# Token-major key staging in the preparation of attention B: two SBUF buffers, a ScalarE evacuation of the raw keys, and the semaphores around them

A Trainium2 kernel in raw Bass, reviewed for correctness before it was run.

## The reference

~~~python
import numpy as np
import jax
import jax.numpy as jnp
def _softmax(x, axis=-1):
    return jax.nn.softmax(x, axis=axis)
def _gelu(x):
    return jax.nn.gelu(x, approximate=True)
def _silu(x):
    return jax.nn.silu(x)
def _sigmoid(x):
    return jax.nn.sigmoid(x)
def _layernorm(x, axis=-1, eps=1e-05):
    m = jnp.mean(x, axis=axis, keepdims=True)
    v = jnp.var(x, axis=axis, keepdims=True)
    return (x - m) / jnp.sqrt(v + eps)
def _scatter_add(tgt, idx, src, axis=0):
    return tgt.at[idx].add(src)
def _segment_sum(src, seg, n):
    return jax.ops.segment_sum(src, seg, n)
kernel_name = 'mk_hybrid_d1_jaxref_r4_f2c84c'
def setup_inputs(seed: int=0):
    np.random.seed(seed)
    _w = jnp.asarray
    def _L0_attn_a_setup():
        import jax, jax.numpy as jnp
        import numpy as np
        D_MODEL = 256
        NUM_HEADS = 16
        BATCH = 2
        SEQ = 512
        def _trunc_normal(key, shape, std):
            return jax.random.truncated_normal(key, -3.0, 3.0, shape, dtype=jnp.float32) * std
        key = jax.random.key(seed)
        kx, kq, kk, kv, ko = jax.random.split(key, 5)
        std = (2.0 / (D_MODEL + D_MODEL)) ** 0.5
        return {'X': jax.random.normal(kx, (BATCH, SEQ, D_MODEL), dtype=jnp.float32), 'q_proj': _trunc_normal(kq, (D_MODEL, D_MODEL), std), 'k_proj': _trunc_normal(kk, (D_MODEL, D_MODEL), std), 'v_proj': _trunc_normal(kv, (D_MODEL, D_MODEL), std), 'o_proj': _trunc_normal(ko, (D_MODEL, D_MODEL), std)}
    _L0_attn_a_in = _L0_attn_a_setup()
    def _L0_attn_b_setup():
        import math
        import jax, jax.numpy as jnp
        import numpy as np
        EXP_SCALING = 10.0
        KEY_SCALE_MAX = math.log(2 ** 16 - 1)
        key = jax.random.key(seed)
        ks = jax.random.split(key, 5)
        B, T, C, nh = (2, 512, 256, 16)
        x = jax.random.normal(ks[0], (B, T, C), dtype=jnp.float32)
        W_k = jax.random.normal(ks[1], (C, C), dtype=jnp.float32) * 0.02
        W_v = jax.random.normal(ks[2], (C, C), dtype=jnp.float32) * 0.02
        W_c = jax.random.normal(ks[3], (C, C), dtype=jnp.float32) * 0.02
        leaky_key_beta = (jnp.linspace(0.5, 5.0, nh).reshape(1, nh, 1, 1) / EXP_SCALING).astype(jnp.float32)
        key_scale = jnp.ones((1, nh, 1, 1), jnp.float32) / EXP_SCALING
        v_coef = jax.random.uniform(ks[4], (1, nh, 1, 1), dtype=jnp.float32)
        val_scale = jnp.full((1, nh, 1, 1), -0.5 / EXP_SCALING, jnp.float32)
        return dict(x=x, W_k=W_k, W_v=W_v, W_c=W_c, leaky_key_beta=leaky_key_beta, key_scale=key_scale, v_coef=v_coef, val_scale=val_scale)
    _L0_attn_b_in = _L0_attn_b_setup()
    def _L0_ffn_setup():
        import jax, jax.numpy as jnp
        import numpy as np
        DIM = 256
        def _reference_tuple_inner(x, W_r, W_k, W_v, mu_r, mu_k):
            B, T, C = x.shape
            x_prev = jnp.concatenate([jnp.zeros((B, 1, C), x.dtype), x[:, :-1, :]], axis=1)
            xr = mu_r * x + (1.0 - mu_r) * x_prev
            xk = mu_k * x + (1.0 - mu_k) * x_prev
            r = jax.nn.sigmoid(jnp.einsum('btc,dc->btd', xr, W_r))
            k = jnp.einsum('btc,dc->btd', xk, W_k)
            k_act = jnp.square(jax.nn.relu(k))
            out = r * jnp.einsum('btc,dc->btd', k_act, W_v)
            new_state = x[:, -1, :]
            return (out, new_state)
        key = jax.random.key(seed)
        ks = jax.random.split(key, 6)
        B, T, C = (8, 512, DIM)
        x = jax.random.normal(ks[0], (B, T, C), dtype=jnp.float32)
        s = 1.0 / np.sqrt(C)
        W_r = jax.random.uniform(ks[1], (C, C), jnp.float32, -s, s)
        W_k = jax.random.uniform(ks[2], (C, C), jnp.float32, -s, s)
        W_v = jax.random.uniform(ks[3], (C, C), jnp.float32, -s, s)
        mu_r = jax.random.uniform(ks[4], (C,), jnp.float32)
        mu_k = jax.random.uniform(ks[5], (C,), jnp.float32)
        return {'x': x, 'W_r': W_r, 'W_k': W_k, 'W_v': W_v, 'mu_r': mu_r, 'mu_k': mu_k}
    _L0_ffn_in = _L0_ffn_setup()
    _d = {'L0_attn_a_X': _L0_attn_a_in['X'], 'L0_attn_a_q_proj': _L0_attn_a_in['q_proj'], 'L0_attn_a_k_proj': _L0_attn_a_in['k_proj'], 'L0_attn_a_v_proj': _L0_attn_a_in['v_proj'], 'L0_attn_a_o_proj': _L0_attn_a_in['o_proj'], 'L0_attn_b_W_k': _L0_attn_b_in['W_k'], 'L0_attn_b_W_v': _L0_attn_b_in['W_v'], 'L0_attn_b_W_c': _L0_attn_b_in['W_c'], 'L0_attn_b_leaky_key_beta': _L0_attn_b_in['leaky_key_beta'], 'L0_attn_b_key_scale': _L0_attn_b_in['key_scale'], 'L0_attn_b_v_coef': _L0_attn_b_in['v_coef'], 'L0_attn_b_val_scale': _L0_attn_b_in['val_scale'], 'L0_ffn_W_r': _L0_ffn_in['W_r'], 'L0_ffn_W_k': _L0_ffn_in['W_k'], 'L0_ffn_W_v': _L0_ffn_in['W_v'], 'L0_ffn_mu_r': _L0_ffn_in['mu_r'], 'L0_ffn_mu_k': _L0_ffn_in['mu_k']}
    _x0 = _d['L0_attn_a_X']
    _d['L0_attn_a_X'] = jax.random.normal(jax.random.fold_in(jax.random.key(seed), 1), (4, 2048, 256), dtype=_x0.dtype)
    del _x0
    return _d
def reference(L0_attn_a_X, L0_attn_a_q_proj, L0_attn_a_k_proj, L0_attn_a_v_proj, L0_attn_a_o_proj, L0_attn_b_W_k, L0_attn_b_W_v, L0_attn_b_W_c, L0_attn_b_leaky_key_beta, L0_attn_b_key_scale, L0_attn_b_v_coef, L0_attn_b_val_scale, L0_ffn_W_r, L0_ffn_W_k, L0_ffn_W_v, L0_ffn_mu_r, L0_ffn_mu_k):
    def _L0_attn_a_ref(X, q_proj, k_proj, v_proj, o_proj):
        import jax, jax.numpy as jnp
        import numpy as np
        D_MODEL = 256
        NUM_HEADS = 16
        BATCH = 2
        SEQ = 512
        def _trunc_normal(key, shape, std):
            return jax.random.truncated_normal(key, -3.0, 3.0, shape, dtype=jnp.float32) * std
        B, S, D = X.shape
        H = NUM_HEADS
        d_k = D // H
        q_w = q_proj.reshape(H, d_k, D)
        k_w = k_proj.reshape(H, d_k, D)
        v_w = v_proj.reshape(H, d_k, D)
        o_w = o_proj.reshape(D, H, d_k).transpose(1, 0, 2)
        q = jnp.einsum('hkd,bsd->bhsk', q_w, X)
        k = jnp.einsum('hkd,bsd->bhsk', k_w, X)
        v = jnp.einsum('hkd,bsd->bhsk', v_w, X)
        scale = 1.0 / jnp.sqrt(jnp.asarray(d_k, dtype=X.dtype))
        scores = jnp.einsum('bhqk,bhsk->bhqs', q, k) * scale
        causal = jnp.tril(jnp.ones((S, S), dtype=bool))
        scores = jnp.where(causal, scores, jnp.asarray(-jnp.inf, dtype=scores.dtype))
        attn = jax.nn.softmax(scores, axis=-1)
        attn_out = jnp.einsum('bhqs,bhsk->bhqk', attn, v)
        return jnp.einsum('hdv,bhsv->bsd', o_w, attn_out)
    def _L0_attn_b_ref(x, W_k, W_v, W_c, leaky_key_beta, key_scale, v_coef, val_scale):
        import math
        import jax, jax.numpy as jnp
        import numpy as np
        EXP_SCALING = 10.0
        KEY_SCALE_MAX = math.log(2 ** 16 - 1)
        B, T, C = x.shape
        nh = leaky_key_beta.shape[1]
        hs = C // nh
        k = (x @ W_k.T).reshape(B, T, nh, hs).transpose(0, 2, 1, 3)
        t = jnp.arange(T)
        dec = t[:, None] - t[None, :]
        causal = dec >= 0
        dec_f = jnp.where(causal, dec, 0).astype(x.dtype)
        beta = jnp.abs(leaky_key_beta).reshape(nh, 1, 1) * EXP_SCALING
        coef = jnp.where(causal[None], jnp.exp(-dec_f[None] * beta), 0.0)
        k = jnp.einsum('hij,bhjd->bhid', coef, k)
        k = k / (jnp.linalg.norm(k, axis=-1, keepdims=True) + 1e-10)
        k = k * jnp.exp(jnp.minimum(EXP_SCALING * key_scale, KEY_SCALE_MAX))
        v = (x @ W_v.T).reshape(B, T, nh, hs).transpose(0, 2, 1, 3)
        v_shift = jnp.concatenate([v[:, :, 1:], jnp.zeros_like(v[:, :, :1])], axis=2)
        v = (1.0 - v_coef) * v_shift + v_coef * v
        v = v / (jnp.linalg.norm(v, axis=-1, keepdims=True) + 1e-10)
        v = v * jnp.exp(EXP_SCALING * val_scale)
        q = k[:, :, 1:]
        att = jnp.einsum('bhqd,bhkd->bhqk', q, k)
        mask = t[None, :] <= t[:T - 1, None]
        att = jnp.where(mask[None, None], att, -jnp.inf)
        att = jax.nn.softmax(att, axis=-1)
        y1 = jnp.einsum('bhqk,bhkd->bhqd', att, v)
        y = jnp.concatenate([jnp.zeros_like(y1[:, :, :1]), y1], axis=2)
        y = y.transpose(0, 2, 1, 3).reshape(B, T, C)
        return y @ W_c.T
    def _L0_ffn_ref(x, W_r, W_k, W_v, mu_r, mu_k):
        import jax, jax.numpy as jnp
        import numpy as np
        DIM = 256
        def _reference_tuple_inner(x, W_r, W_k, W_v, mu_r, mu_k):
            B, T, C = x.shape
            x_prev = jnp.concatenate([jnp.zeros((B, 1, C), x.dtype), x[:, :-1, :]], axis=1)
            xr = mu_r * x + (1.0 - mu_r) * x_prev
            xk = mu_k * x + (1.0 - mu_k) * x_prev
            r = jax.nn.sigmoid(jnp.einsum('btc,dc->btd', xr, W_r))
            k = jnp.einsum('btc,dc->btd', xk, W_k)
            k_act = jnp.square(jax.nn.relu(k))
            out = r * jnp.einsum('btc,dc->btd', k_act, W_v)
            new_state = x[:, -1, :]
            return (out, new_state)
        return _reference_tuple_inner(x, W_r, W_k, W_v, mu_r, mu_k)[0]
    x = L0_attn_a_X
    x = x + _L0_attn_a_ref(_layernorm(x, axis=-1), L0_attn_a_q_proj, L0_attn_a_k_proj, L0_attn_a_v_proj, L0_attn_a_o_proj)
    x = x + _L0_ffn_ref(_layernorm(x, axis=-1), L0_ffn_W_r, L0_ffn_W_k, L0_ffn_W_v, L0_ffn_mu_r, L0_ffn_mu_k)
    x = x + _L0_attn_b_ref(_layernorm(x, axis=-1), L0_attn_b_W_k, L0_attn_b_W_v, L0_attn_b_W_c, L0_attn_b_leaky_key_beta, L0_attn_b_key_scale, L0_attn_b_v_coef, L0_attn_b_val_scale)
    x = x + _L0_ffn_ref(_layernorm(x, axis=-1), L0_ffn_W_r, L0_ffn_W_k, L0_ffn_W_v, L0_ffn_mu_r, L0_ffn_mu_k)
    return x
_drawn_inputs = setup_inputs
def setup_inputs(seed=0):
    import zlib
    import numpy as np
    out = dict(_drawn_inputs(seed))
    spreads = {'L0_attn_b_key_scale': (0.10000000149011612, 0.6),
     'L0_attn_b_val_scale': (-0.05000000074505806, 0.6)}
    factors = {'L0_attn_b_W_k': 5.495,
     'L0_attn_b_W_v': 4.756,
     'L0_attn_b_W_c': 4.783,
     'L0_attn_b_leaky_key_beta': 64.0,
     'L0_attn_b_v_coef': 8.0,
     'L0_ffn_mu_r': 3.248}
    for name, (base, spread) in spreads.items():
        noise = np.random.default_rng([zlib.crc32(name.encode()), seed]).standard_normal(out[name].shape)
        drawn = base * np.exp(spread * noise) if base else spread * noise
        out[name] = jnp.asarray(drawn.astype(out[name].dtype))
    for name, factor in factors.items():
        out[name] = (out[name] * factor).astype(out[name].dtype)
    return out
~~~

## The kernel before

This version passed the check below.

Parts that the change does not touch are left out, as marked.

~~~python
from contextlib import ExitStack
import concourse.bass as bass
from concourse import mybir
F32 = mybir.dt.float32
BF16 = mybir.dt.bfloat16
I32 = mybir.dt.int32
ACT = mybir.ActivationFunctionType
ALU = mybir.AluOpType
AX_X = mybir.AxisListType.X
P = 128
B, S, D, H = 4, 2048, 256, 16
DK = D // H
KT = D // P
NT = S // P
CH = 512
NCH = S // CH
TB = CH // P
HG = 4
NHG = H // HG
HS = 32
EPS = 1e-5
NORM_EPS = 1e-10
SCALE = {"A": DK ** -0.5, "B": 1.0}
EXP_SCALING = 10.0
KEY_SCALE_MAX = 11.090339630053647
SAFE = 64.0
NEG = -1.0e30
FLOOR = -1.0e20
K_PART = (0, 1, 2, 0, 1, 0)
Q_PART = (0, 0, 0, 1, 1, 2)
PART_RUNS = ((0, 0, 0, 3), (0, 3, 0, 2), (0, 5, 0, 1), (1, 0, 0, 1), (1, 1, 0, 1), (1, 2, 0, 2), (1, 4, 1, 2))
assert all((K_PART, Q_PART)[_s][_r:_r + _n] == tuple(range(_p, _p + _n)) for _s, _r, _p, _n in PART_RUNS)
MROW = DK * len(K_PART)
KROWS = MROW + 3
RSQRT_MAGIC = 0x5F3759DF
WQ, WK, WV, WO, FR, FK, FV, BK, BV, BC = range(10)
# ... lines 37 to 50 left out
GB = 2
NS_BUF = 3
NP_BUF = 6
BANKS = score_banks()
GROUPS = [BANKS[0:1], BANKS[1:2]] + [BANKS[i:i + GB] for i in range(2, len(BANKS), GB)]
NG = len(GROUPS)
GROUP_END = [sum(len(grp) for grp in GROUPS[:g + 1]) for g in range(NG)]
BANK_AT = [(g, n) for g, grp in enumerate(GROUPS) for n in range(len(grp))]
DIAG = [[(g, grp[0][-1][5], len(grp[0])) for g, grp in enumerate(GROUPS) if grp[0][0][0] == qc and grp[0][0][1] >= TB * qc]
        for qc in range(NCH)]
DIAG_GROUPS = [g for groups in DIAG for g, _, _ in groups]
ND = len(DIAG_GROUPS)
# ... lines 63 to 76 left out
VALUE_SETS = value_sets()
LAST_GROUP = [max(BANK_AT[i][0] for st, _, _ in VALUE_SETS for i, u in st if u[0] == qc) for qc in range(NCH)]
TURN_GROUP = [g + 4 for g in LAST_GROUP]
LOADS = len(PART_RUNS) + 2
FIRST_LOADS = [LOADS] + [len(PART_RUNS)] * (NCH - 1)
assert NG % NS_BUF == 0 and 2 * NG % NP_BUF == 0
MAX_GB = 2
MAX_BUF = NS_BUF * GB // MAX_GB
assert MAX_GB == GB
MAX_PIECES = []
# ... lines 87 to 91 left out
NMP = len(MAX_PIECES)
FIRST_O = [LAST_GROUP[NCH - 2] + 6, LAST_GROUP[NCH - 2] + 9]
FIRST_PROJ = [LAST_GROUP[NCH - 2] + 12, LAST_GROUP[NCH - 2] + 14]
FIRST_LN = [LAST_GROUP[NCH - 2] + 24, LAST_GROUP[NCH - 2] + 27]
FIRST_BANK = 6 + NCH % 2
assert FIRST_LN[1] + 2 < NG
DVE_STEPS = 1024
def hybrid_kernel(nc, t, out):
    with ExitStack() as ctx:
        def sb(name, shape, dt=F32):
            return ctx.enter_context(nc.sbuf_tensor(name, shape, dt))
        def sem(name):
            return ctx.enter_context(nc.semaphore(name))
        part_d = {"A": nc.dram_tensor("part_a", (2, 3 * DK, H, S), BF16, kind="Internal").ap(),
                  "B": nc.dram_tensor("part_b", (1, 3 * DK, H, S), BF16, kind="Internal").ap()}
        rows_d = nc.dram_tensor("max_rows", (2, 3, HG * S), BF16, kind="Internal").ap()
# ... lines 108 to 110 left out
        v_all = sb("v_all", [P, NT, D])
        o_tok = sb("o_tok", [P, NT, D])
        stage = sb("stage", [P, 4, HG * S], BF16)
        v_st = sb("v_st", [P, 2, NT, HG, HS])
        probs = sb("probs", [P, NP_BUF, GB * CH])
        last_parts = sb("last_parts", [P, 2, 3, CH], BF16)
        o_ev = sb("o_ev", [P, 2, CH])
        ident = sb("ident", [P, P])
        ident_b = sb("ident_b", [P, P], BF16)
        mask_qk = {a: sb(f"mask_qk_{a}", [P, P], BF16) for a in "AB"}
# ... lines 121 to 131 left out
        ln_mv = sb("ln_mv", [P, TB, 2])
        nw_v = sb("nw_v", [P, P])
        nw_y = sb("nw_y", [P, P])
        v_fac = sb("v_fac", [P, 2, TB * H])
# ... lines 136 to 149 left out
            return ap.bitcast(F32)
        low = f32_view(stage[:, 0:2, :].rearrange("p a n -> p (a n)"))
        high = f32_view(stage[:, 2:4, :].rearrange("p a n -> p (a n)"))
        def low_buf(i):
            return low[:, i * 1024:(i + 1) * 1024]
        xnt = [low_buf(i).rearrange("p (t d) -> p t d", t=TB) for i in range(2)]
        x_r = low_buf(2).rearrange("p (k n) -> p k n", k=KT)
        first_oT = x_r
        x_k = low_buf(3).rearrange("p (k n) -> p k n", k=KT)
        k_act = low_buf(4).rearrange("p (k n) -> p k n", k=KT)
        r_gate = low_buf(5).rearrange("p (t d) -> p t d", t=TB)
        x_diff = low_buf(6).rearrange("p (k n) -> p k n", k=KT)
        xn3T = low_buf(7).rearrange("p (k n) -> p k n", k=KT)
        kT = high[:, 0:KT * S].rearrange("p (k n) -> p k n", k=KT)
        vT = high[:, KT * S:2 * KT * S].rearrange("p (k n) -> p k n", k=KT)
        w_nat = high[:, 0:10 * 512].rearrange("p (w m d) -> p w m d", w=10, m=KT)
        xnt_a = [o_tok[:, TB * i:TB * (i + 1), :] for i in range(2)]
        sq_k, sq_v = (o_tok[:, TB * i:TB * (i + 1), :].rearrange("p t d -> p (t d)") for i in range(2))
        kn_tok = o_tok[:, 2 * TB:3 * TB, :]
        v_mix = o_tok[:, 3 * TB:4 * TB, :].rearrange("p t d -> p (t d)").rearrange("p (k n) -> p k n", k=KT)
        pf = probs[:, :, :].rearrange("p a n -> p (a n)")
        parts = [pf[:, at:at + 768].bitcast(BF16).rearrange("p (r n) -> p r n", r=3) for at in (0, 768)]
        parts += [last_parts[:, i] for i in range(2)]
        oT = pf[:, 1536:2560].rearrange("p (k n) -> p k n", k=KT)
        v_diff = oT
        sq_b = [pf[:, 3072 + i * 256:3328 + i * 256].bitcast(BF16) for i in range(4)]
        rest = [pf[:, 4096 + i * CH:4096 + (i + 1) * CH] for i in range(2)]
        ps = ctx.enter_context(nc.psum_tensor("ps", [P, 8, CH], F32))
        def bank2(i):
            return ps[:, i:i + 2, :].rearrange("p a n -> p (a n)")
        def ffn_bank(p, c):
            return 6 if p == 1 and c + 1 < NCH else 2
        def tok_bank(bk0, tb):
            return ps[:, bk0 + tb // 2, (tb % 2) * D:(tb % 2 + 1) * D]
        s_w = [sem(f"weight_loaded{i}") for i in range(10)]
        s_par = sem("params_loaded")
        s_rows_set = sem("max_rows_set")
# ... lines 187 to 230 left out
        s_kact = sem("k_squared")
        s_fv = sem("ffn_in_psum")
        s_gated = sem("ffn_gated")
        s_x2 = sem("ffn_residual")
        s_kb = sem("b_keys_in_psum")
        s_kraw = sem("b_keys_copied")
        s_vb = sem("b_values_in_psum")
        s_vraw = sem("b_values_copied")
        s_scan = sem("b_keys_decayed")
        s_vd = sem("b_value_difference")
        s_vm = sem("b_values_mixed")
        s_kt = sem("b_keys_token_major")
        s_vt = sem("b_values_token_major")
        s_sqk = sem("b_key_squares")
        s_sqv = sem("b_value_squares")
        s_kn = sem("b_keys_normed")
        s_vall = sem("b_values_normed")
        s_vtok = sem("b_values_in_place")
        s_vfac = sem("b_value_factors")
        s_knT = sem("b_keys_channel_major")
        s_hB = sem("b_key_high_part")
        s_r1B = sem("b_key_rest")
        s_midB = sem("b_key_mid_part")
        s_lowB = sem("b_key_low_part")
        s_partsB = [sem(f"b_key_stored{i}") for i in range(4)]
        s_out = [sem(f"out_stored{c}") for c in range(NCH)]
        s_held = sem("wait_passed")
        att = {}
        for a in "AB":
            att[a] = {n: sem(f"{n}_{a}") for n in (
                "kq0", "kq1", *(f"kq_first{c}" for c in range(NCH)), "scores", "probs", "p_free", "vst",
                "masked", "o_ev", "o_T", "o_free", "o_step", "mx_scores", "mx_used", "mx_col", "mx_T", "mx_step", "mx_row",
                "mx_dma")}
        def held(eng):
            eng.sem_inc(s_held, 1)
        def at_most(value, high):
            return nc.s_assert_within(value, 0, high, skip_runtime_bounds_check_because="the branch excludes the last pass")
        block = ctx.enter_context(nc.Block())
        @block.sync
        def _(sp):
# ... lines 271 to 290 left out
            def load_parts(a, u, hg, cols, done):
                for side, r, part, n in PART_RUNS:
                    src = part_d[a][(1 - side) if a == "A" else 0, part * DK:(part + n) * DK,
                                    bass.ds(hg * HG, HG), cols]
                    dst = stage[r * DK:(r + n) * DK, 2 * u + side, :].rearrange("e (j n) -> e j n", j=HG)[:, :, cols]
                    sp.dma_start(dst, src).then_inc(att[a][done], 16)
            def load_rows(a, u, done):
                for side in range(2):
                    sp.dma_start(stage[MROW:KROWS, 2 * u + side, :], rows_d[side]).then_inc(att[a][done], 16)
            def load_group(a, u, hg, inst):
                sp.wait_ge(att[a]["p_free"], (inst + 1) * NG)
# ... lines 302 to 320 left out
            def attend(a, b):
                with sp.Fori(0, NHG // 2) as g:
# ... lines 323 to 326 left out
                    with sp.If(g < NHG // 2 - 1):
                        load_group(a, 0, at_most(g * 2 + 2, NHG - 1), inst + 2)
            def store_part(a, side, m, i, c, done):
                for r in range(3):
                    sp.dma_start(part_d[a][side, r * DK:(r + 1) * DK, m * (H // KT):(m + 1) * (H // KT),
# ... lines 332 to 336 left out
            with sp.Fori(0, B) as b:
                load_rows("A", 0, "kq_first0")
                for c in range(NCH):
                    for i in range(4):
                        sp.wait_ge(s_low, (b * NCH + c) * 4 + i + 1)
                        store_part("A", i % 2, i // 2, i, c, s_parts[i])
                        if i == (1 if c + 1 == NCH else 3):
                            for side in range(2):
                                sp.wait_ge(s_parts[side], (b * NCH + c + 1) * 48)
                            load_parts("A", 0, 0, slice(c * CH, (c + 1) * CH), f"kq_first{c}")
                for i in range(4):
# ... lines 348 to 378 left out
        def _(pool):
            steps = [0]
            def step(ins):
                steps[0] += 1
                ins.then_inc(s_pool, 1)
            def settle():
                pool.wait_ge(s_pool, steps[0])
            step(pool.memset(ident[:, :], 0.0))
# ... lines 387 to 438 left out
            def mix(b, p):
                for c in range(NCH):
# ... lines 441 to 448 left out
                    pool.wait_ge(s_relu, f + 1)
                    pool.tensor_tensor(k_act, k_act, k_act, ALU.mult).then_inc(s_kact, 1)
            with pool.Fori(0, B) as b:
                def low_keys(c):
# ... lines 453 to 474 left out
                for c in range(NCH):
# ... lines 476 to 481 left out
                    pool.tensor_tensor(v_chunk, v_chunk, v_fac[:, c % 2, :].unsqueeze(2)
                                       .to_broadcast([P, TB * H, DK]), ALU.mult).then_inc(s_vall, 1)
                    if c >= 1:
                        low_keys(c - 1)
# ... lines 486 to 492 left out
        def _(act):
            for i in range(10):
                act.wait_ge(s_wt_ps, i + 1)
                nc.scalar.copy(wT[:, i].rearrange("p k n -> p (k n)"), ps[:, i % 8, :]).then_inc(s_wt, 1)
            act.wait_ge(s_par, 6 * 16)
            nc.scalar.activation(head_col[:, 0:1], head_col[:, 0:1], ACT.Abs).then_inc(s_hp, 1)
# ... lines 499 to 502 left out
            def channel_major(dst, pair, ready, want, done):
                act.wait_ge(ready, want)
                nc.scalar.copy(dst, ps[:, pair:pair + 2, :]).then_inc(done, 1)
            def mid_part(rest_ready, base, i, buf, done):
                act.wait_ge(rest_ready, base + i + 1)
                nc.scalar.copy(parts[buf][:, 1, :], rest[i % 2]).then_inc(done, 1)
            def ln_copy(kind, n, pair, dst):
                channel_major(dst, pair, s_lnT[kind], n + 1, s_lnC[kind])
            def first_copy(b, p, gi):
# ... lines 512 to 514 left out
                if gi == FIRST_O[0]:
                    act.wait_ge(s_first_oT, n + 1)
                    nc.scalar.copy(first_oT[:, 0, :], src).then_inc(s_first_oC, 1)
                elif gi == FIRST_O[1]:
                    act.wait_ge(s_oTp, f + 1)
                    nc.scalar.copy(first_oT[:, 1, :], src).then_inc(s_oTc, 1)
                elif gi == FIRST_LN[0]:
                    act.wait_ge(s_first_lnT, n + 1)
                    nc.scalar.copy(xnT[:, 0, 1:1 + CH], src).then_inc(s_first_lnC, 1)
                else:
                    act.wait_ge(s_lnT["ffn"], f + 1)
                    nc.scalar.copy(xnT[:, 1, 1:1 + CH], src).then_inc(s_lnC["ffn"], 1)
            def attend(a, b, g, left_used):
                sm = att[a]
                for u in range(2):
                    inst = b * NHG + g * 2 + u
                    for gi, grp in enumerate(GROUPS):
                        if u == 0 and gi == NP_BUF - 2:
                            act.wait_ge(*left_used)
                        if gi in DIAG_GROUPS:
                            act.wait_ge(sm["masked"], inst * ND + DIAG_GROUPS.index(gi) + 1)
                        else:
                            act.wait_ge(sm["scores"], inst * NG + gi + 1)
                        act.wait_ge(sm["p_free"], P_FREE_0 + inst * NG + gi + 1 - NP_BUF)
                        w = len(grp) * CH
                        nc.scalar.activation(
                            probs[:, (u * NG + gi) % NP_BUF, 0:w],
                            ps[:, GB * (gi % NS_BUF):GB * (gi % NS_BUF) + len(grp), :].rearrange("p a n -> p (a n)"),
                            ACT.Exp, scale=SCALE[a]).then_inc(sm["probs"], 1)
                        if u == 1 and gi - 2 in FIRST_O + FIRST_LN:
                            with act.If(g > NHG // 2 - 2):
                                first_copy(b, "AB".index(a), gi - 2)
            def b_squares(b, c):
                act.wait_ge(s_kt, b * NCH + c + 1)
                nc.scalar.activation(sq_k, bank2(0), ACT.Square).then_inc(s_sqk, 1)
                act.wait_ge(s_vt, b * NCH + c + 1)
                nc.scalar.activation(sq_v, bank2(2), ACT.Square).then_inc(s_sqv, 1)
                nc.scalar.copy(v_all[:, TB * c:TB * (c + 1), :].rearrange("p t d -> p (t d)"),
                               bank2(2)).then_inc(s_vtok, 1)
            def mix(b, p):
                f0 = b * 2 * NCH + p * NCH
                e0 = b * NCH
                def o_copy(c):
                    channel_major(oT, 0, s_oTp, f0 + c + 1, s_oTc)
                def ffn_input(c):
                    ln_copy("ffn", f0 + c, 4, xnT[:, :, c * CH + 1:c * CH + 1 + CH])
                def b_inputs(c):
                    cols = slice(c * CH, (c + 1) * CH)
                    channel_major(vT[:, :, cols], 6, s_vb, e0 + c + 1, s_vraw)
                    channel_major(kT[:, :, cols], 4, s_kb, e0 + c + 1, s_kraw)
                for c in range(NCH):
                    f = f0 + c
                    if c + 1 < NCH:
                        o_copy(c + 1)
                    if p == 0 and c >= 1:
                        ffn_input(c)
# ... lines 571 to 575 left out
                    if c >= 1:
                        act.wait_ge(s_x2, f)
                    nc.scalar.activation(r_gate.rearrange("p t d -> p (t d)"), bank2(6),
                                         ACT.Sigmoid).then_inc(s_sig, 1)
                    if p == 1 and c + 1 < NCH:
# ... lines 581 to 589 left out
            with act.Fori(0, B) as b:
                ln_copy("a", b * NCH, 0, xnT[:, :, 1:1 + CH])
                for c in range(NCH):
# ... lines 593 to 595 left out
                    for i in range(4):
                        act.wait_ge(s_qk, e * 4 + i + 1)
                        if c >= 1:
                            act.wait_ge(s_parts[i], e * 48)
                        nc.scalar.copy(parts[i][:, 0, :], ps[:, 4 + i, :])
                        nc.scalar.activation(sq_b[i], ps[:, 4 + i, :], ACT.Square).then_inc(s_h, 1)
                        if i >= 1:
# ... lines 603 to 606 left out
                    act.wait_ge(s_v, e + 1)
                    nc.scalar.copy(v_all[:, TB * c:TB * (c + 1), :].rearrange("p t d -> p (t d)"),
                                   bank2(2)).then_inc(s_vcopy, 1)
                for i in range(2):
                    act.wait_ge(s_parts[i], (b + 1) * NCH * 48)
# ... lines 612 to 615 left out
                for c in range(1, NCH + 2):
# ... lines 617 to 622 left out
                    if c <= NCH:
                        buf = 2 * ((c - 1) % 2)
                        for i in range(2):
                            act.wait_ge(s_knT, (e - 1) * 2 + i + 1)
                            if c >= 3:
                                act.wait_ge(s_partsB[buf + i], (b * 2 + (c - 1) // 2) * 48)
                            nc.scalar.copy(parts[buf + i][:, 0, :], ps[:, 4 + buf + i, :]).then_inc(s_hB, 1)
                for i in range(2):
                    act.wait_ge(s_partsB[i], (b + 1) * 96)
# ... lines 632 to 636 left out
        def _(pe):
# ... lines 638 to 681 left out
            def row_maxima(a, u, j, n, probs_before):
# ... lines 683 to 699 left out
                pe.wait_ge(sm["mx_col"], n + 1)
                pe.transpose(ps[0:NT, 6, 0:P], row_max[:, :], ident[:, :]).then_inc(sm["mx_T"], 1)
                pe.wait_ge(sm["mx_dma"], (n + 1) * 48)
            def first_chunk(b, p, inst, gi):
# ... lines 704 to 717 left out
                if gi == FIRST_O[0]:
                    pe.wait_ge(att["AB"[p]]["o_free"], inst * NCH + NCH + 1)
                    turn_half(o_tok[:, 0:TB, :], 0).then_inc(s_first_oT, 1)
                elif gi == FIRST_O[1]:
                    pe.wait_ge(s_first_oC, n + 1)
                    turn_half(o_tok[:, 0:TB, :], 1).then_inc(s_oTp, 1)
                elif gi == FIRST_PROJ[0]:
                    pe.wait_ge(s_oTc, f + 1)
# ... lines 726 to 735 left out
            def attend(a, b):
# ... lines 737 to 792 left out
                def turn(inst, qc):
                    pe.wait_ge(sm["o_ev"], inst * NCH + qc + 1)
                    for tb in range(TB):
                        last = pe.transpose(ps[:, 6 + qc % 2, tb * P:(tb + 1) * P],
                                            o_ev[:, qc % 2, tb * P:(tb + 1) * P], ident[:, :])
                    last.then_inc(sm["o_T"], 1)
                begin(0, 0, b * NHG, None, fresh=True)
# ... lines 800 to 824 left out
                            products(u, inst, gi)
                            for qc in range(NCH - 1):
                                if gi == TURN_GROUP[qc]:
                                    turn(inst, qc)
                            if u == 1 and gi in FIRST_O + FIRST_PROJ + FIRST_LN:
                                with pe.If(g > NHG // 2 - 2):
                                    first_chunk(b, "AB".index(a), inst, gi)
                            if gi == NS_BUF:
                                if u == 1:
                                    turn(inst - 1, NCH - 1)
                                else:
                                    with pe.If(g > 0):
                                        turn(inst - 1, NCH - 1)
                return lambda: turn(b * NHG + NHG - 1, NCH - 1)
            def b_tokens(b, c):
                e = b * NCH + c
                pe.wait_ge(s_scan, e + 1)
                if c >= 1:
                    pe.wait_ge(s_kn, e)
                to_tokens(0, kT[:, :, c * CH:(c + 1) * CH]).then_inc(s_kt, 1)
                pe.wait_ge(s_vm, e + 1)
                if c == 0:
                    pe.wait_ge(s_gated, b * 2 * NCH + NCH)
                else:
                    pe.wait_ge(s_vtok, e)
                to_tokens(2, v_mix).then_inc(s_vt, 1)
            def mix(b, p, last_turn):
                f0 = b * 2 * NCH + p * NCH
                e0 = b * NCH
                def o_turn(c):
                    pe.wait_ge(att["AB"[p]]["o_free"], ((b + 1) * NHG - 1) * NCH + c + 3)
                    to_channels(0, o_tok[:, TB * c:TB * (c + 1), :]).then_inc(s_oTp, 1)
                def o_project(c):
                    pe.wait_ge(s_oTc, f0 + c + 1)
                    if c == 1 or p == 1:
                        pe.wait_ge(s_res, f0 + c)
                    else:
# ... lines 862 to 935 left out
            with pe.Fori(0, B) as b:
# ... lines 937 to 945 left out
                for c in range(NCH):
# ... lines 947 to 961 left out
                    else:
                        pe.wait_ge(s_nmax, e)
                    for side in range(2):
                        for kt in range(KT):
                            last = pe.matmul(ps[0:H, side, :], head_sel[:, kt, :], sq_b[2 * kt + side],
                                             start=(kt == 0), stop=(kt == KT - 1))
                    last.then_inc(s_nrm, 1)
                pe.wait_ge(s_flc, b + 1)
                held(pe)
                pe.matmul(ps[0:1, 0, 0:H], fl_col[:, :], ident[0:H, 0:H], start=True, stop=True).then_inc(s_flr, 1)
                pe.wait_ge(s_fl, b + 1)
                held(pe)
                pe.wait_ge(s_vcopy, (b + 1) * NCH)
                last_turn = attend("A", b)
                mix(b, 0, last_turn)
                for c in range(1, NCH + 1):
                    e = b * NCH + c
                    if c < NCH:
                        b_tokens(b, c)
                    pe.wait_ge(s_kn, e)
                    if c == 1:
                        pe.wait_ge(s_kraw, (b + 1) * NCH)
                    for kt in range(KT):
                        if c >= 3:
                            pe.wait_ge(s_r1B, (e - 3) * 2 + kt + 1)
                        bk = 4 + 2 * ((c - 1) % 2) + kt
                        for tb in range(TB):
                            last = pe.transpose(ps[:, bk, tb * P:(tb + 1) * P],
                                                kn_tok[:, tb, kt * P:(kt + 1) * P], ident[:, :])
                        last.then_inc(s_knT, 1)
                pe.wait_ge(s_vtok, (b + 1) * NCH)
                pe.wait_ge(s_r1B, (b + 1) * NCH * 2 - 2)
                last_turn = attend("B", b)
                mix(b, 1, last_turn)
        @block.vector
        def _(dve):
            for a in "AB":
                dve.sem_inc(att[a]["o_free"], 2)
            steps, base = [0], [0]
            def step(ins):
                steps[0] += 1
                ins.then_inc(s_dve, 1)
            def settle():
                dve.wait_ge(s_dve, base[0] + steps[0])
            def rsqrt(n):
                v, y, w = nw_v[:, 0:n], nw_y[:, 0:n], nw_u[:, 0:n]
                step(nc.vector.tensor_scalar(y.bitcast(I32), v.bitcast(I32), 1, None, ALU.arith_shift_right))
                settle()
                step(nc.vector.tensor_scalar(y.bitcast(I32), y.bitcast(I32), -1.0, float(RSQRT_MAGIC), ALU.mult,
                                             ALU.add))
                settle()
                for _ in range(3):
                    step(nc.vector.tensor_tensor(w, y, y, ALU.mult))
                    settle()
                    step(nc.vector.scalar_tensor_tensor(w, w, -0.5, v, ALU.mult, ALU.mult))
                    settle()
                    step(nc.vector.scalar_tensor_tensor(y, w, 1.5, y, ALU.add, ALU.mult))
                    settle()
            def layernorm(c, kind, n, dst, before):
                for tb in range(TB):
                    step(nc.vector.bn_stats(ln_st[:, tb, :], x_res[:, TB * c + tb, :]))
                settle()
                held(dve)
                for tb in range(TB):
                    step(nc.vector.bn_aggr(ln_mv[:, tb, :], ln_st[:, tb, :]))
                settle()
                step(nc.vector.tensor_scalar(nw_v[:, 0:TB], ln_mv[:, :, 1], EPS, None, ALU.add))
                settle()
                rsqrt(TB)
                if before:
                    dve.wait_ge(s_lnT[kind], n + 1 - before)
                for tb in range(TB):
                    last = nc.vector.tensor_scalar(dst[:, tb, :], x_res[:, TB * c + tb, :],
                                                   ln_mv[:, tb, 0:1], nw_y[:, tb:tb + 1], ALU.subtract, ALU.mult)
                last.then_inc(s_ln[kind], 1)
                dve.wait_ge(s_ln[kind], n + 1)
# ... lines 1038 to 1047 left out
            nc.vector.tensor_tensor(head_row[:, 2, :], head_row[:, 0, :], head_row[:, 0, :],
                                    ALU.mult).then_inc(s_hp, 1)
            dve.wait_ge(s_hp, 5)
            nc.vector.tensor_scalar(flags["B"][:, 0:H], head_row[:, 2, :], SAFE, None, ALU.is_gt)
            nc.vector.tensor_reduce(fl_any[:, :], head_row[:, 2, :].rearrange("o (g j) -> o g j", j=HG), AX_X,
                                    ALU.max).then_inc(s_hp, 1)
            dve.wait_ge(s_hp, 6)
# ... lines 1055 to 1062 left out
            with dve.Fori(0, B) as b:
# ... lines 1064 to 1070 left out
                def row_maxima(a, n):
# ... lines 1072 to 1083 left out
                    mt = ps[0:NT, 6, 0:P]
                    nc.vector.tensor_scalar(m_part[0][:, :], mt, -1.0, None, ALU.mult).then_inc(sm["mx_step"], 1)
                    dve.wait_ge(sm["mx_step"], n * 3 + 1)
                    nc.vector.scalar_tensor_tensor(m_rest[:, :], mt, -1.0, m_part[0][:, :], ALU.mult,
# ... lines 1088 to 1093 left out
                def first_residual(p):
                    n = b * 2 + p
                    for half, (ready, want, done) in enumerate(((s_first_proj, n + 1, s_first_res),
                                                                (s_oproj, n * NCH + 1, s_res))):
                        res = x_res[:, half * (TB // 2):(half + 1) * (TB // 2), :].rearrange("p t d -> p (t d)")
                        dve.wait_ge(ready, want)
                        nc.vector.tensor_tensor(res, res, ps[:, FIRST_BANK, :], ALU.add).then_inc(done, 1)
                    dve.wait_ge(s_res, n * NCH + 1)
                    layernorm(0, "ffn", n * NCH, xnt[0], 0)
                    held(dve)
                def attend(a):
# ... lines 1105 to 1123 left out
                    def masks(hg, groups):
                        inst = b * NHG + hg
                        for gi, at, n in groups:
# ... lines 1127 to 1133 left out
                            else:
                                units = units.rearrange("p b (n w) -> p b n w", w=P)[:, :, 0:at // P + 1:at // P, :]
                                mask = mask_kq[a][:, :].unsqueeze(1).unsqueeze(1).to_broadcast([P, nb, n, P])
                            nc.vector.tensor_tensor(units, units, mask, ALU.add).then_inc(sm["masked"], 1)
                    def take(hg, qc):
                        inst = b * NHG + hg
                        dve.wait_ge(sm["p_free"], P_FREE_0 + inst * NG + LAST_GROUP[qc] + 1)
                        nc.vector.tensor_copy(o_ev[:, qc % 2, :], ps[:, 6 + qc % 2, :]).then_inc(sm["o_ev"], 1)
                    def normalise(hg, qc):
# ... lines 1143 to 1151 left out
                        nc.vector.tensor_tensor(
                            dst.rearrange("p t (j e) -> p t j e", j=HG), o[:, :, :, 0:DK],
                            rec[:, :, :].unsqueeze(3).to_broadcast([P, TB, HG, DK]),
                            ALU.mult).then_inc(sm["o_free"], 1)
                    def ahead(hg):
                        begin(hg)
# ... lines 1158 to 1193 left out
                def mix_values(c):
                    e = b * NCH + c
                    dve.wait_ge(s_vd, e + 1)
                    if c >= 1:
                        dve.wait_ge(s_vt, e)
                    n = CH if c + 1 < NCH else CH - 1
                    for kt in range(KT):
# ... lines 1201 to 1207 left out
                def mix(p):
# ... lines 1209 to 1211 left out
                    def attention_residual(c):
                        dve.wait_ge(s_oproj, f0 + c + 1)
                        nc.vector.tensor_tensor(chunk(c), chunk(c), bank2(2), ALU.add).then_inc(s_res, 1)
                        dve.wait_ge(s_res, f0 + c + 1)
                        layernorm(c, "ffn", f0 + c, xnt[0], min(c, 1))
# ... lines 1217 to 1230 left out
                    def ffn_residual(c):
# ... lines 1232 to 1234 left out
                        gate = r_gate.rearrange("p t d -> p (t d)")
                        nc.vector.tensor_tensor(gate, gate, bank2(ffn_bank(p, c)), ALU.mult).then_inc(s_gated, 1)
                        dve.wait_ge(s_gated, f + 1)
                        nc.vector.tensor_tensor(chunk(c), chunk(c), gate, ALU.add).then_inc(s_x2, 1)
                        dve.wait_ge(s_x2, f + 1)
                    def b_layernorm(c):
# ... lines 1241 to 1266 left out
                for c in range(NCH):
# ... lines 1268 to 1272 left out
                    dve.wait_ge(s_nrm, e + 1)
                    nc.vector.tensor_reduce(n_max[:, :, c:c + 1], ps[0:H, 0:2, :], AX_X, ALU.max).then_inc(s_nmax, 1)
                dve.wait_ge(s_nmax, (b + 1) * NCH)
                step(nc.vector.tensor_reduce(n_top[:, :], n_max[:, :, :], AX_X, ALU.max))
                settle()
                step(nc.vector.tensor_tensor(fl_prod[:, :], n_top[:, 0:1], n_top[:, 1:2], ALU.mult))
                settle()
                nc.vector.tensor_scalar(fl_col[:, :], fl_prod[:, :], 1.1 * SCALE["A"] ** 2, SAFE * SAFE, ALU.mult,
                                        ALU.is_gt).then_inc(s_flc, 1)
                dve.wait_ge(s_flr, b + 1)
                nc.vector.tensor_copy(flags["A"][:, 0:H], ps[0:1, 0, 0:H])
                step(nc.vector.tensor_reduce(fl_any[:, :], ps[0:1, 0, 0:H].rearrange("o (g j) -> o g j", j=HG), AX_X,
                                             ALU.max))
                settle()
                held(dve)
                nc.vector.tensor_copy(flags["A"][:, H:H + NHG], fl_any[:, :]).then_inc(s_fl, 1)
                dve.wait_ge(s_fl, b + 1)
                held(dve)
                attend("A")
                mix(0)
                def norm(c):
                    e = b * NCH + c
                    nh = TB * H
                    for side, (ready, sq) in enumerate(((s_sqk, sq_k), (s_sqv, sq_v))):
                        dve.wait_ge(ready, e + 1)
                        step(nc.vector.tensor_reduce(nw_v[:, side * nh:(side + 1) * nh],
                                                     sq.rearrange("p (g e) -> p g e", e=DK), AX_X, ALU.add))
                    if c + 1 == NCH:
                        split_keys(c - 1)
                    settle()
                    step(nc.vector.tensor_scalar(nw_v[:, :], nw_v[:, :], 1.0e-30, None, ALU.max))
                    settle()
                    rsqrt(P)
                    step(nc.vector.tensor_tensor(nw_u[:, :], nw_v[:, :], nw_y[:, :], ALU.mult))
                    settle()
                    step(nc.vector.tensor_scalar(nw_u[:, :], nw_u[:, :], NORM_EPS, None, ALU.add))
                    settle()
                    step(nc.vector.reciprocal(nw_y[:, :], nw_u[:, :]))
                    settle()
                    key_fac = nw_y[:, 0:nh]
                    if c >= 2:
                        dve.wait_ge(s_vall, e - 1)
                    for side, dst in enumerate((key_fac, v_fac[:, c % 2, :])):
                        last = nc.vector.tensor_tensor(
                            dst.rearrange("p (t h) -> p t h", t=TB),
                            nw_y[:, side * nh:(side + 1) * nh].rearrange("p (t h) -> p t h", t=TB),
                            scale_row[:, side, :].unsqueeze(1).to_broadcast([P, TB, H]), ALU.mult)
                        if side == 0:
                            step(last)
                        else:
                            last.then_inc(s_vfac, 1)
                    settle()
                    if c >= 1:
                        dve.wait_ge(s_knT, 2 * e)
                    nc.vector.tensor_tensor(
                        kn_tok.rearrange("p t (h e) -> p (t h) e", e=DK), bank2(0).rearrange("p (g e) -> p g e", e=DK),
                        key_fac.unsqueeze(2).to_broadcast([P, nh, DK]), ALU.mult).then_inc(s_kn, 1)
                def split_keys(c):
                    e = b * NCH + c
                    buf = 2 * (c % 2)
                    for i in range(2):
                        split_rest(4 + buf + i, buf + i, s_hB, e * 2, i, s_r1B, s_lowB, low_before=(c >= 1))
                mix_values(1)
                for c in range(NCH):
                    norm(c)
                    if c + 2 < NCH:
                        scan(c + 2)
                    if 1 <= c < NCH - 1:
                        split_keys(c - 1)
                    if c + 2 < NCH:
                        mix_values(c + 2)
                split_keys(NCH - 1)
                attend("B")
                mix(1)
                assert steps[0] <= DVE_STEPS
                dve.sem_inc(s_dve, DVE_STEPS - steps[0])
_WEIGHTS = ["L0_attn_a_q_proj", "L0_attn_a_k_proj", "L0_attn_a_v_proj", "L0_attn_a_o_proj", "L0_ffn_W_r", "L0_ffn_W_k",
            "L0_ffn_W_v", "L0_attn_b_W_k", "L0_attn_b_W_v", "L0_attn_b_W_c"]
_OTHERS = {"X": "L0_attn_a_X", "beta": "L0_attn_b_leaky_key_beta", "key_scale": "L0_attn_b_key_scale",
           "v_coef": "L0_attn_b_v_coef", "val_scale": "L0_attn_b_val_scale", "mu_r": "L0_ffn_mu_r",
           "mu_k": "L0_ffn_mu_k"}
def kernel(**inputs):
# ... lines 1355 to 1360 left out
    for name in _WEIGHTS + list(_OTHERS.values()):
        a = _np.ascontiguousarray(inputs[name])
        arrays[f"in_{name}"] = a
        aps[name] = nc.dram_tensor(f"in_{name}", a.shape, _mybir.dt.from_np(a.dtype), kind="ExternalInput").ap()
    out = nc.dram_tensor("out_0", (B, S, D), F32, kind="ExternalOutput").ap()
# ... lines 1366 to 1371 left out
~~~

## The change

The change frees PSUM banks 0 and 1 sooner while the keys of attention B are normalised. ScalarE copies the raw token-major keys out of PSUM right after squaring them, and VectorE scales them in place in SBUF. `kn_tok` becomes two buffers used alternately by chunk, so TensorE can turn the next chunk without waiting for the whole norm chain of the current one. Two semaphores, `s_ktok` and `s_len`, carry the new dependencies.

~~~diff
--- before.py
+++ after.py
@@ -164,9 +164,9 @@
         vT = high[:, KT * S:2 * KT * S].rearrange("p (k n) -> p k n", k=KT)
         w_nat = high[:, 0:10 * 512].rearrange("p (w m d) -> p w m d", w=10, m=KT)
         xnt_a = [o_tok[:, TB * i:TB * (i + 1), :] for i in range(2)]
         sq_k, sq_v = (o_tok[:, TB * i:TB * (i + 1), :].rearrange("p t d -> p (t d)") for i in range(2))
-        kn_tok = o_tok[:, 2 * TB:3 * TB, :]
+        kn_tok = [o_tok[:, 2 * TB:3 * TB, :], low_buf(3).rearrange("p (t d) -> p t d", t=TB)]
         v_mix = o_tok[:, 3 * TB:4 * TB, :].rearrange("p t d -> p (t d)").rearrange("p (k n) -> p k n", k=KT)
         pf = probs[:, :, :].rearrange("p a n -> p (a n)")
         parts = [pf[:, at:at + 768].bitcast(BF16).rearrange("p (r n) -> p r n", r=3) for at in (0, 768)]
         parts += [last_parts[:, i] for i in range(2)]
@@ -245,8 +245,10 @@
         s_sqv = sem("b_value_squares")
         s_kn = sem("b_keys_normed")
         s_vall = sem("b_values_normed")
         s_vtok = sem("b_values_in_place")
+        s_ktok = sem("b_keys_in_place")
+        s_len = sem("b_lengths")
         s_vfac = sem("b_value_factors")
         s_knT = sem("b_keys_channel_major")
         s_hB = sem("b_key_high_part")
         s_r1B = sem("b_key_rest")
@@ -544,12 +546,18 @@
                         if u == 1 and gi - 2 in FIRST_O + FIRST_LN:
                             with act.If(g > NHG // 2 - 2):
                                 first_copy(b, "AB".index(a), gi - 2)
             def b_squares(b, c):
-                act.wait_ge(s_kt, b * NCH + c + 1)
+                e = b * NCH + c
+                if c >= 1:
+                    act.wait_ge(s_len, 2 * e)
+                act.wait_ge(s_kt, e + 1)
                 nc.scalar.activation(sq_k, bank2(0), ACT.Square).then_inc(s_sqk, 1)
-                act.wait_ge(s_vt, b * NCH + c + 1)
+                act.wait_ge(s_vt, e + 1)
                 nc.scalar.activation(sq_v, bank2(2), ACT.Square).then_inc(s_sqv, 1)
+                if c >= 2:
+                    act.wait_ge(s_knT, 2 * (e - 1))
+                nc.scalar.copy(kn_tok[c % 2].rearrange("p t d -> p (t d)"), bank2(0)).then_inc(s_ktok, 1)
                 nc.scalar.copy(v_all[:, TB * c:TB * (c + 1), :].rearrange("p t d -> p (t d)"),
                                bank2(2)).then_inc(s_vtok, 1)
             def mix(b, p):
                 f0 = b * 2 * NCH + p * NCH
@@ -839,9 +847,9 @@
             def b_tokens(b, c):
                 e = b * NCH + c
                 pe.wait_ge(s_scan, e + 1)
                 if c >= 1:
-                    pe.wait_ge(s_kn, e)
+                    pe.wait_ge(s_ktok, e)
                 to_tokens(0, kT[:, :, c * CH:(c + 1) * CH]).then_inc(s_kt, 1)
                 pe.wait_ge(s_vm, e + 1)
                 if c == 0:
                     pe.wait_ge(s_gated, b * 2 * NCH + NCH)
@@ -986,9 +994,9 @@
                             pe.wait_ge(s_r1B, (e - 3) * 2 + kt + 1)
                         bk = 4 + 2 * ((c - 1) % 2) + kt
                         for tb in range(TB):
                             last = pe.transpose(ps[:, bk, tb * P:(tb + 1) * P],
-                                                kn_tok[:, tb, kt * P:(kt + 1) * P], ident[:, :])
+                                                kn_tok[(c - 1) % 2][:, tb, kt * P:(kt + 1) * P], ident[:, :])
                         last.then_inc(s_knT, 1)
                 pe.wait_ge(s_vtok, (b + 1) * NCH)
                 pe.wait_ge(s_r1B, (b + 1) * NCH * 2 - 2)
                 last_turn = attend("B", b)
@@ -1294,13 +1302,14 @@
                     e = b * NCH + c
                     nh = TB * H
                     for side, (ready, sq) in enumerate(((s_sqk, sq_k), (s_sqv, sq_v))):
                         dve.wait_ge(ready, e + 1)
-                        step(nc.vector.tensor_reduce(nw_v[:, side * nh:(side + 1) * nh],
-                                                     sq.rearrange("p (g e) -> p g e", e=DK), AX_X, ALU.add))
+                        nc.vector.tensor_reduce(nw_v[:, side * nh:(side + 1) * nh],
+                                                sq.rearrange("p (g e) -> p g e", e=DK), AX_X,
+                                                ALU.add).then_inc(s_len, 1)
                     if c + 1 == NCH:
                         split_keys(c - 1)
-                    settle()
+                    dve.wait_ge(s_len, 2 * (e + 1))
                     step(nc.vector.tensor_scalar(nw_v[:, :], nw_v[:, :], 1.0e-30, None, ALU.max))
                     settle()
                     rsqrt(P)
                     step(nc.vector.tensor_tensor(nw_u[:, :], nw_v[:, :], nw_y[:, :], ALU.mult))
@@ -1321,13 +1330,12 @@
                             step(last)
                         else:
                             last.then_inc(s_vfac, 1)
                     settle()
-                    if c >= 1:
-                        dve.wait_ge(s_knT, 2 * e)
-                    nc.vector.tensor_tensor(
-                        kn_tok.rearrange("p t (h e) -> p (t h) e", e=DK), bank2(0).rearrange("p (g e) -> p g e", e=DK),
-                        key_fac.unsqueeze(2).to_broadcast([P, nh, DK]), ALU.mult).then_inc(s_kn, 1)
+                    dve.wait_ge(s_ktok, e + 1)
+                    keys = kn_tok[c % 2].rearrange("p t (h e) -> p (t h) e", e=DK)
+                    nc.vector.tensor_tensor(keys, keys, key_fac.unsqueeze(2).to_broadcast([P, nh, DK]),
+                                            ALU.mult).then_inc(s_kn, 1)
                 def split_keys(c):
                     e = b * NCH + c
                     buf = 2 * (c % 2)
                     for i in range(2):
~~~

## The check

The check is the build for the chip, then a run in the instruction-level simulator with its race detector on. The run must end, and the outputs must be finite and agree with the reference within bounds. The ways it can end:

A. it passes
B. a data race: two accesses to the same memory (SBUF, PSUM or DRAM) that nothing orders, a PSUM bank conflict among them
C. a semaphore race: a wait that different increments can meet, or an increment or clear that is not ordered with a wait and can change what the wait sees
D. deadlock or hang: instructions wait on each other for ever, whether the build finds the cycle, the simulator stops, or the run times out
E. NaN or inf turns up in an output or on the way
F. wrong values: finite, but they differ from the reference by more than the check allows
G. a read of memory that was never written or still holds another tile's data, or an access out of bounds
H. the build refuses the kernel: no space, an operand or instruction that the hardware rules do not allow, or a check of the builder such as low-precision accumulation
I. the chip stops the program with an error

## The review, before the run

**Storage of the second buffer (highest risk).** `low_buf(3)` is not private memory. `low` is an fp32 view of `stage[:, 0:2, :]`, so `low_buf(3)` is fp32 3072..4095. That is bf16 6144..8191 of `stage[:, 0, :]`: side 0 of slot u = 0, head j = 3, all 2048 columns.

`load_parts(a, 0, 0, cols, ...)` writes that memory on partitions 0..95, and `load_rows` writes it on partitions 96..98. A load of chunk c covers columns 512c..512c+511 of j = 3, which is exactly `kn_tok[1][:, c, :]`.

For A the load follows each chunk's store: `load_parts("A", 0, 0, slice(c * CH, (c + 1) * CH), f"kq_first{c}")`. The B half of the sync block is left out. However, `att` holds `kq_first{c}` for both attentions, and PE's shared `attend` starts with `begin(0, 0, b * NHG, None, fresh=True)`. B very probably loads chunk by chunk too.

The old layout fits that reading.

Timeline under that reading:
- `split_keys(0)` runs after `norm(1)`, so chunk 0 can be stored and reloaded around `norm(2)` and `norm(3)`.
- ScalarE writes `kn_tok[1]` for chunk 3 after `act.wait_ge(s_knT, 2 * (e - 1))`, which covers only the transposes of chunk 1.
- VectorE then scales the buffer and PE reads it in its trip c = 4.

None of these three waits on a `kq_first` semaphore, and the diff adds no wait in the sync block. Chunk 0's load and chunk 3's copy would both write `kn_tok[1][0:96, 0, :]` unordered. `load_rows` for B has the same problem on three partitions. Only a hidden SP wait that covers chunk 3's transposes, such as one for its low parts, would make this safe.

**Earlier use of the same bytes.** PE reads `x_k` in the last FFN chunk of `mix(b, 0)`. ScalarE first writes `kn_tok[1]` after `s_kt` of chunk 1, later in PE's order. Safe.

**Reuse of `kn_tok`.** Chunk c−2 is fully transposed when `s_knT` reaches 2(e−1), at two increments per chunk. The PE index `(c - 1) % 2` matches the chunk being turned. `kn_tok[0]` is `o_tok` chunk 2, long read by the output turn. Safe among these engines.

**PSUM banks 0 and 1.** PE writes, and ScalarE reads twice (Square, then copy). VectorE no longer reads them. `pe.wait_ge(s_ktok, e)` covers both reads, since the copy follows the Square on ScalarE. Before `attend("B")`, `s_kn` of chunk 3 implies `s_ktok` of chunk 3. Safe.

**`sq_k`/`sq_v`.** The old protection through `s_kn` is replaced by `act.wait_ge(s_len, 2 * e)`. There are two reductions per chunk and 8 per batch, so the wait needs exactly the reductions of earlier chunks. Safe.

**`nw_v`.** `dve.wait_ge(s_len, 2 * (e + 1))` replaces the settle. `steps` no longer counts the two reductions, and the padding to `DVE_STEPS` follows `steps[0]`. Safe.

**In-place scaling.** VectorE waits `s_ktok >= e + 1` before reading and writing `keys`, and `key_fac` is settled. PE waits on `s_kn`. Exact in-place fp32, same shape `[P, 64, 16]`. Values are unchanged.

**Deadlock.** `b_tokens(c)` needs `s_ktok` and `s_vtok` of c−1, both from `b_squares(c-1)`. `b_squares(c)` needs `s_len` of `norm(c-1)`, whose reductions wait directly only on the squares of c−1. PE turns chunk c−2 before it issues `s_kt` of c, so the `s_knT` wait is already met. `split_keys(2)` inside `norm(3)` waits for ScalarE's copy after `b_squares(3)`, whose `s_len` wait counts only the reductions through chunk 2. No cycle.

**Semaphores and build.** `s_ktok` has only ScalarE as incrementer and `s_len` only VectorE. Two more semaphores should fit within the Trainium skill overview's 256 per core. No new SBUF is allocated.

The place that deserves the least trust is `low_buf(3)` in the `kn_tok` list, against the first loads of attention B. If those loads are early, the race detector should report them before the head-3 keys show as wrong values.

Chances: A 27%, B 59%, C 1%, D 3%, E 1%, F 7%, G 1%, H 1%, I 0%.

Forecast: B.

## The result

The version failed with a data race.

~~~text
RaceCondition: Single-core race (core 0)
WRITE(stage) without proper synchronization with prior op WRITE(stage) that updates kq_first0_B to 16, but this WRITE only waited on kq_first0_B >= 0. The prior op is SDMA packets on HWDGE queue of SP (qSPDynamicHW) engines 0,1,2 (#127 on engine 0).
Prior Instruction I-531 :  SP DMACopy out=[dt.bfloat16@stage_set+3145728:[[32768, 3], [1, 8192]]] in=[dt.bfloat16@max_rows_set:[[8192, 3], [1, 8192]]] queue=qSPDynamicHW mode=Copy oob_is_err=True cce_op=AluOpType.bypass single_packet=False ant_dge_precooked=True  update:S[kq_first0_B]+=16
Current Instruction I-2772 : ACT TensorCopy out=[dt.float32@stage_set+3072:[[16384, 128], [1, 1024]]] in=[dt.float32@ps_set:[[4096, 128], [1, 1024]]]  update:S[b_keys_in_place]++1
~~~

## The repair

A later version passed the same check. Against the failing version:

~~~diff
--- before.py
+++ after.py
@@ -159,26 +159,27 @@
         k_act = low_buf(4).rearrange("p (k n) -> p k n", k=KT)
         r_gate = low_buf(5).rearrange("p (t d) -> p t d", t=TB)
         x_diff = low_buf(6).rearrange("p (k n) -> p k n", k=KT)
         xn3T = low_buf(7).rearrange("p (k n) -> p k n", k=KT)
         kT = high[:, 0:KT * S].rearrange("p (k n) -> p k n", k=KT)
         vT = high[:, KT * S:2 * KT * S].rearrange("p (k n) -> p k n", k=KT)
         w_nat = high[:, 0:10 * 512].rearrange("p (w m d) -> p w m d", w=10, m=KT)
         xnt_a = [o_tok[:, TB * i:TB * (i + 1), :] for i in range(2)]
         sq_k, sq_v = (o_tok[:, TB * i:TB * (i + 1), :].rearrange("p t d -> p (t d)") for i in range(2))
-        kn_tok = [o_tok[:, 2 * TB:3 * TB, :], low_buf(3).rearrange("p (t d) -> p t d", t=TB)]
         v_mix = o_tok[:, 3 * TB:4 * TB, :].rearrange("p t d -> p (t d)").rearrange("p (k n) -> p k n", k=KT)
         pf = probs[:, :, :].rearrange("p a n -> p (a n)")
         parts = [pf[:, at:at + 768].bitcast(BF16).rearrange("p (r n) -> p r n", r=3) for at in (0, 768)]
         parts += [last_parts[:, i] for i in range(2)]
         oT = pf[:, 1536:2560].rearrange("p (k n) -> p k n", k=KT)
         v_diff = oT
         sq_b = [pf[:, 3072 + i * 256:3328 + i * 256].bitcast(BF16) for i in range(4)]
+        kn_tok = [o_tok[:, 2 * TB:3 * TB, :],
+                  pf[:, 3072:4096].rearrange("p (t d) -> p t d", t=TB)]
         rest = [pf[:, 4096 + i * CH:4096 + (i + 1) * CH] for i in range(2)]
         ps = ctx.enter_context(nc.psum_tensor("ps", [P, 8, CH], F32))
         def bank2(i):
             return ps[:, i:i + 2, :].rearrange("p a n -> p (a n)")
         def ffn_bank(p, c):
             return 6 if p == 1 and c + 1 < NCH else 2
         def tok_bank(bk0, tb):
             return ps[:, bk0 + tb // 2, (tb % 2) * D:(tb % 2 + 1) * D]
         s_w = [sem(f"weight_loaded{i}") for i in range(10)]
~~~

## Which parts matter

Each of these was run through the same check:

- only the part of the repair at lines 176 to 176 (from `rest = [pf[:, 4096 + i * CH:4096 + (i + 1) * CH] for i in range(2)]`) of the failing version: passed the check

## Why

The fault is the second entry of the new list: `kn_tok = [o_tok[:, 2 * TB:3 * TB, :], low_buf(3).rearrange("p (t d) -> p t d", t=TB)]`. `low_buf(3)` is a view of `stage`, the tensor into which SP loads the operands of attention B. The change gave ScalarE and VectorE new writes into it while a load could already be under way.

The two addresses in the message decode as follows. `stage` is `[P, 4, HG * S]` in bf16, so one partition holds 4 × 8192 = 32768 bf16, or 16384 fp32.

- **Prior write.** The offset 3145728 is 96 × 32768, so it starts at partition 96, column 0. `MROW` is 16 × 6 = 96 and `KROWS` is 99. The write covers three partitions, 96 to 98, with 8192 bf16 each, comes from `max_rows`, and adds to `kq_first0_B`. It is the side-0 copy of `load_rows` for B into slot u = 0. It covers fp32 columns 0 to 4095 there.
- **Current write.** Offset 3072 with 1024 fp32 on 128 partitions is `low_buf(3)`. Its source starts at bank 0 of `ps`, and it adds to `b_keys_in_place`. It is `nc.scalar.copy(kn_tok[c % 2].rearrange("p t d -> p (t d)"), bank2(0)).then_inc(s_ktok, 1)` with odd c.

They overlap on partitions 96 to 98, fp32 columns 3072 to 4095, which is head j = 3 of side 0.

In `b_squares` ScalarE waits on `s_len`, `s_kt`, `s_vt` and, for c ≥ 2, `s_knT`. These count work of VectorE and TensorE on the keys and values. None waits on `kq_first0_B`, which is what "only waited on kq_first0_B >= 0" says. In the version before, `kn_tok` was a slice of `o_tok` alone, so these key writes did not touch `stage`.

The repair moves the second buffer to `pf[:, 3072:4096].rearrange("p (t d) -> p t d", t=TB)`. A slot of `probs` is `GB * CH` = 1024 wide, so this is exactly slot 3, the place of `sq_b`.

- **Around it.** While B's keys are prepared, the named views of `pf` beside it are `parts` (0 to 1535), `oT`/`v_diff` (1536 to 2559) and `rest` (4096 to 5119). None overlaps it.
- **Before it.** `sq_b` belongs to the preparation of A.
- **After it.** The first Exp of B into slot 3 waits for scores that TensorE issues after its last key transposes.

This cures the fault. The memory is no longer shared with the load, and no wait was added to quiet the detector.

The part run decides which lines matter. The insertion before `rest = ...` alone passed, because it rebinds `kn_tok` before any use. Deleting the old definition is only tidying. The semaphores `s_ktok` and `s_len`, the ScalarE copy and the in-place scaling are unchanged in the passing version.

The evidence does not settle several points. Chunks 1 and 3 write the same addresses, so the message does not tell which copy was caught. The load is the one that brings `kq_first0_B` to 16, its first increment, which points to the first batch. It also does not tell whether the chunk loads of B's first group raced as well, since the run stopped at this pair. The SP lines that issue B's loads are left out; only the message shows that the load came without an ordering wait.

## On a chip

Yes, it can do harm: the DMA and ScalarE write different data to the same bytes with nothing between them, so key values may replace part of the max rows, or max rows may land in the keys before TensorE turns them. The overview page of the Trainium skill calls unsynchronised access to the same memory by independent engines a real hazard, and the overlap comes from the code and the message. No chip run is shown, and whether the output would change visibly depends on timing and on left-out lines that read those rows.

## The review in hindsight

The forecast was right. The deciding step was to resolve `low_buf(3)` to its bytes: "That is bf16 6144..8191 of `stage[:, 0, :]`: side 0 of slot u = 0, head j = 3". The next step set those bytes against `load_parts` and `load_rows`, and asked whether any wait of the new writers names a `kq_first` semaphore.

The emphasis was slightly off. The review worked out chunk 0's load against chunk 3's copy, and gave the pair that was reported one sentence: "`load_rows` for B has the same problem on three partitions." The row load was the stronger suspect. For A it is issued by `load_rows("A", 0, "kq_first0")` ahead of the whole chunk loop and needs no stored key part, so a like order for B needs no timeline through `split_keys`.

## What to carry to other kernels

When a change places a new buffer in a view of a shared tensor, resolve the view to partitions and bytes and list every writer of those bytes, prefetching DMAs on other queues included. A region that looks idle to the compute engines may already be the target of the next phase's load, and even an overlap of three partitions is a race. Ask which of the two must come first: if the loaded data is wanted later, the load has to be held back until the last reader of the new buffer has finished, since a writer that merely waited for the load would overwrite that data. Memory that no load touches in that time avoids the conflict with the load. Semaphores between the compute engines do not by themselves order the new writer against the DMA; let the chain of waits reach the DMA's issue or its completion semaphore.
